# A change to a kernel

A Trainium2 kernel in raw Bass. Each change is traced through the code before it is run; then its result is given, and at the end why.

## The inputs

From the reference program:

~~~python
kernel_name = 'mk_prb_d4_jaxref_r8_775e81'
~~~

The reference program's inputs, by name, type and shape:

~~~text
L0_attn_inputs: float32 [16, 256, 128]
L0_attn_W_in: float32 [128, 512]
L0_attn_K_conv: float32 [4, 1, 256]
L0_attn_b_conv: float32 [256]
L0_attn_W_x: float32 [128, 96]
L0_attn_W_dt: float32 [64, 256]
L0_attn_b_dt: float32 [256]
L0_attn_A_log: float32 [256, 16]
L0_attn_D: float32 [256]
L0_attn_W_out: float32 [256, 128]
L0_attn_b_out: float32 [128]
L0_ffn_norm_weight: float32 [128]
L0_ffn_router_weight: float32 [16, 128]
L0_ffn_router_bias: float32 [16]
L0_ffn_fc1_weight: float32 [12, 512, 128]
L0_ffn_fc1_bias: float32 [12, 512]
L0_ffn_fc2_weight: float32 [12, 128, 512]
L0_ffn_fc2_bias: float32 [12, 128]
L0_ffn_constant_vectors: float32 [2, 128]
L1_attn_Wq: float32 [128, 128]
L1_attn_bq: float32 [128]
L1_attn_Wk: float32 [128, 128]
L1_attn_bk: float32 [128]
L1_attn_Wv: float32 [128, 128]
L1_attn_bv: float32 [128]
L1_attn_Wo: float32 [128, 128]
L1_attn_bo: float32 [128]
L1_ffn_w1: float32 [8, 352, 128]
L1_ffn_w2: float32 [8, 128, 352]
L1_ffn_w3: float32 [8, 352, 128]
L1_ffn_new_w1: float32 [1, 352, 128]
L1_ffn_new_w2: float32 [1, 128, 352]
L1_ffn_new_w3: float32 [1, 352, 128]
L1_ffn_gate_weight: float32 [8, 128]
L1_ffn_new_gate_weight: float32 [1, 128]
L1_ffn_gate_bias: float32 [1]
L2_attn_w_qkv: float32 [128, 384]
L2_attn_b_qkv: float32 [384]
L2_attn_a_q: float32 [8, 16]
L2_attn_b_q: float32 [16, 8]
L2_attn_a_v: float32 [8, 16]
L2_attn_b_v: float32 [16, 8]
L2_attn_w_proj: float32 [128, 128]
L2_attn_b_proj: float32 [128]
L2_ffn_ln_g: float32 [128]
L2_ffn_ln_b: float32 [128]
L2_ffn_attn_w: float32 [128, 128]
L2_ffn_attn_b: float32 [128]
L2_ffn_gate_w: float32 [128, 8]
L2_ffn_w1: float32 [8, 128, 512]
L2_ffn_b1: float32 [8, 512]
L2_ffn_w2: float32 [8, 512, 128]
L2_ffn_b2: float32 [8, 128]
L2_ffn_next_w: float32 [128, 128]
L2_ffn_next_b: float32 [128]
L3_attn_ln_g: float32 [128]
L3_attn_ln_b: float32 [128]
L3_attn_W_in: float32 [128, 640]
L3_attn_b_in: float32 [640]
L3_attn_W_out: float32 [256, 128]
L3_attn_b_out: float32 [128]
L3_attn_gamma_q: float32 [128]
L3_attn_beta_q: float32 [128]
L3_attn_gamma_k: float32 [128]
L3_attn_beta_k: float32 [128]
L3_ffn_wg: float32 [128, 8]
L3_ffn_w1: float32 [8, 128, 512]
L3_ffn_b1: float32 [8, 512]
L3_ffn_w2: float32 [8, 512, 128]
L3_ffn_b2: float32 [8, 128]
~~~

## The kernel

This version passes the check below. Parts that the changes do not touch are left out, as marked.

~~~python
from collections import namedtuple
from contextlib import ExitStack, contextmanager
import concourse.bass as bass
from concourse import mybir
F32 = mybir.dt.float32
BF16 = mybir.dt.bfloat16
I32 = mybir.dt.int32
ALU = mybir.AluOpType
ACT = mybir.ActivationFunctionType
AX_X = mybir.AxisListType.X
P = 128
D = 128
BATCH, T = 16, 256
N = BATCH * T
NT = N // P
QT = T // P
# ... lines 17 to 20 left out
ROW, ID, WEIGHT, BLANKS = D + 2, D, D + 1, 4
TAKEN = -1e30
EXP_CENTRE = 2e-6
DI, DS, DTR, TAPS = 256, 16, 64, 4
DC = DI // P
# ... lines 26 to 36 left out
    def __init__(self, eng, sem, base=0):
        self.eng, self.sem, self.base, self.n = eng, sem, base, 0
# ... lines 39 to 47 left out
def section(nc, title, *names):
    sems = [nc.alloc_semaphore(f"{title}_{n}") for n in names]
    with ExitStack() as ctx:
        def sb(name, shape, dt=F32):
            return ctx.enter_context(nc.sbuf_tensor(f"{title}_{name}", shape, dt))
        yield namedtuple("Section", names + ("sems", "sb"))(*sems, sems, sb)
    nc.clear_and_free_semaphores(sems)
    nc.all_engine_barrier()
def rows(ap):
    return ap.rearrange("p a b -> p (a b)")
# ... lines 58 to 84 left out
def normalise(nc, g, title, src, dst, dst_t, scale_col=None, bias_col=None, pool_job=None,
              router=None, n_exp=0, disp=None, arriving=(), router_scale=None, prefetch=None, second=None, raw=False,
              table=None, beside=None):
    G = 4
    LB = 7
    RAW_ROOTS = 2
    with section(nc, title, "cols_in", "stats_done", "aggr_done", "var_ready", "std_ready", "rstd_step", "xn_ready",
                 "turned", "t_ready", "job_done", "router_in", "router_scaled", "zeroed", "logits_done", "row_in", "r2_step",
                 "r2_sqrt", "xr_ready", "centre_set", "centred", "w_ready", *ROUTE, *MIX) as s:
        W = s.sb("router", [P, max(n_exp, 1)])
# ... lines 95 to 101 left out
        cols = s.sb("norm_cols", [P, 2])
# ... lines 103 to 114 left out
        with nc.Block() as block:
# ... lines 116 to 246 left out
            def _(act):
# ... lines 248 to 261 left out
                for b in range(NT // G):
# ... lines 263 to 266 left out
                    to = dst_t[:, b * G * P:(b + 1) * G * P]
                    if scale_col is not None:
                        nc.scalar.activation(to, g.ps[:, b % LB, :], ACT.Identity, scale=cols[:, 0:1],
                                             bias=cols[:, 1:2]).then_inc(s.t_ready, 1)
# ... lines 271 to 295 left out
    c.step(v.tensor_scalar(var[:], var[:], -0.5, 1.5, ALU.mult, ALU.add))
    c.step(v.tensor_tensor(r2[:], var[:], inv[:], ALU.mult))
# ... lines 298 to 329 stand in the diff
            return 1 if ch == BESIDE + 1 else 7
        def z_bank(ch):
            return 2 if ch == BESIDE + 1 else 4
        def before(ch):
            return ch - 2 if ch == BESIDE + 2 else ch - 1
        def cols(ch):
            return slice(ch * CH, (ch + 1) * CH)
        with nc.Block() as block:
            @block.sync
            def _(sp):
# ... lines 340 to 342 left out
                for dst, src in ((f.a_neg, "m_a_log"), (f.d_col, "m_d"), (f.w_out, "m_w_out")):
                    sp.dma_start(dst[:], t[src]).then_inc(f.scan_in, 16)
                for i in range(2):
                    sp.dma_start(ybuf[NEAR + i:NEAR + i + 1, :], t["f0_const"][1 - i:2 - i, :]).then_inc(s.near_in, 16)
# ... lines 347 to 357 stand in the diff
                job.gpsimd(pool)
                pool.wait_ge(s.r_placed, 1)
                for i in range(SCATTERED_IN_FRONT):
                    if i < SCATTERED_IN_FRONT - NCH + 1:
# ... lines 362 to 366 left out
            def _(pe):
                def chunk(ch):
                    x = g.xn_t[:, cols(ch)]
                    if ch == 0:
                        pe.wait_ge(s.delta_in, 64)
                    elif ch == BESIDE + 1:
# ... lines 373 to 381 stand in the diff
                    if ch == 0:
                        pe.wait_ge(s.r_done, 1)
                    elif ch != BESIDE + 1:
                        pe.wait_ge(s.zb_done, before(ch) + 1)
# ... lines 386 to 411 left out
                chunk(BESIDE + 1)
                steps(BESIDE)
                steps(BESIDE + 1)
                chunk(BESIDE + 2)
# ... lines 416 to 427 stand in the diff
                def exponent(ch):
                    act.wait_ge(s.abs_done, ch + 1)
                    nc.scalar.activation(e[:, :, cols(ch)], e[:, :, cols(ch)], ACT.Exp,
                                         scale=-1.0).then_inc(s.exp_done, 1)
# ... lines 432 to 435 left out
                act.wait_ge(r.bias_in, 32)
                for b in range(BATCH):
                    p = b % 2
                    if b == AT_SIGMOID:
# ... lines 440 to 447 stand in the diff
                    nc.scalar.activation(rows(gate[:, p]), g.ps[:, 2 * p + 1, :], ACT.Silu).then_inc(s.gate_ready, 1)
                    for c in range(DC):
# ... lines 450 to 470 stand in the diff
                    logarithm(ch - 1)
                    if ch == BESIDE:
                        absolute(BESIDE + 2)
                act.wait_ge(f.scan_in, 48)
                nc.scalar.activation(f.a_neg[:], f.a_neg[:], ACT.Exp).then_inc(s.neg_a, 1)
                logarithm(NCH - 1)
            @block.vector
            def _(dve):
                def take(ch):
# ... lines 480 to 499 stand in the diff
                    nc.vector.scalar_tensor_tensor(out=d, in0=d, scalar=0.0, in1=e[:, :, cols(ch)],
                                                   op0=ALU.max, op1=ALU.add).then_inc(s.delta_done, 1)
                job.vector(dve)
                dve.wait_ge(s.b_out_in, 16)
# ... lines 504 to 518 left out
                give(BESIDE + 2)
                for ch in range(2, NCH - 1):
                    finish(ch)
# ... lines 522 to 541 stand in the diff
    TURN, UP0, UP1, DOWN0, DOWN1 = 0, 2, 4, 6, 7
    A_TURN, A_UP0, A_UP1 = 2, 4, 6
    GRP, SLOTS = 4, 4
# ... lines 545 to 578 stand in the diff
        def due(q):
            if q < Q_GATHER:
                return 0
            return min(2 * NT, -(-(q - Q_GATHER + 1) * 2 * NT // (Q_LAST - 4 - Q_GATHER)))
        def combined_at(q):
            return range(due(q - 3) // (2 * GRP), due(q - 2) // (2 * GRP)) if 0 <= q < NQ else range(0)
        last_groups = range(due(NQ - 3) // (2 * GRP), NGRP)
        with nc.Block() as block:
# ... lines 587 to 595 stand in the diff
                    sp.dma_start(ew[:, e % 2], t["f0_packed"][e]).then_inc(ew_in[e % 2], 16)
                def load_tokens(e):
                    if e >= 2:
                        sp.wait_ge(s.turned, e - 1)
                    sp.dma_start(exin[:, e % 2], disp[e * CAP0:(e + 1) * CAP0, :].rearrange("(t p) d -> p t d", p=P)
                                 ).then_inc(ex_in[e % 2], 16)
                def store_result(e):
# ... lines 603 to 617 stand in the diff
                    e = phase(q, DOWN1 + 2)
                    if e is not None:
# ... lines 620 to 640 stand in the diff
                    if n == 0:
                        pool.wait_ge(s.stored, NE * 16)
                    if n % (2 * GRP) == 0 and j >= SLOTS:
                        for choice in range(2):
                            pool.wait_ge(weighted[choice], j - SLOTS + 1)
# ... lines 646 to 669 stand in the diff
                    for n in range(due(q - 1), due(q)):
# ... lines 671 to 721 stand in the diff
                        if e is None:
# ... lines 723 to 747 left out
                    if e is not None and part == 1:
                        pe.wait_ge(ex_in[e % 2], (e // 2 + 1) * 16)
                        if e >= 1:
                            pe.wait_ge(s.act_done, e * FC)
                        for i in range(CT):
# ... lines 753 to 803 stand in the diff
                        act.wait_ge(s.turned, e + 1)
                        if e >= 1:
                            act.wait_ge(s.h_ready, e * FC)
                        nc.scalar.copy(ext[:], g.ps[:, E0_BANK, :]).then_inc(s.xt_ready, 1)
                    for half, offset in ((0, A_UP0), (1, A_UP1)):
# ... lines 809 to 811 left out
                        for f, at in ((2 * half, E0_BANK), (2 * half + 1, E1_BANK)):
# ... lines 813 to 815 left out
                            nc.scalar.activation(eht[:, f, :], g.ps[:, at, :], ACT.Gelu,
                                                 bias=ew[:, e % 2, B1 + f:B1 + f + 1]).then_inc(s.act_done, 1)
                def weigh(j, k):
# ... lines 819 to 821 left out
                    else:
                        act.wait_ge(s.combined, 2 * (j - 1) + k + 1)
                    for i in range(GRP):
                        ins = nc.scalar.activation(g.ps[:, weighted_bank[k], i * D:(i + 1) * D],
# ... lines 826 to 851 stand in the diff
                for j in combined_at(NQ - 1):
                    weigh(j, 1)
# ... lines 854 to 860 stand in the diff
                v.memset(g.ps[:, DA:DA + RING, :].rearrange("p k (n t) -> p (k n) t", t=T)[:, :, 0:1], 0.0
                         ).then_inc(s.zeroed, 1)
                def unit(i):
# ... lines 864 to 882 stand in the diff
                        dve.wait_ge(s.stored, e * 16)
                    v.tensor_tensor(eyo[:], g.ps[:, E1_BANK, :].rearrange("p (t d) -> p t d", d=D),
                                    ew[:, e % 2, None, B2:B2 + D].to_broadcast([P, CT, D]), ALU.add).then_inc(s.y_out, 1)
                def combine(j, k):
                    dve.wait_ge(weighted[k], j + 1)
# ... lines 888 to 907 stand in the diff
                    for k in range(2):
                        combine(j, k)
# ... lines 910 to 916 stand in the diff
        for k in range(top):
            pool.indirect_dma_start(disp, bass.IndirectOffsetOnAxis(ap=r.scat_i[:, k, i:i + 1], axis=0),
                                    src[:, i, :], None, bounds_check=disp.shape[0] - 1,
                                    oob_is_err=False).then_inc(done, 16)
ROUTE = ("r_in", "r_iota", "r_step", "r_shift", "r_exp", "r_chosen", "r_pos", "r_placed", "r_done")
def routing(nc, g, s, sb, t, title, n_exp, top, cap, first, r, banks=(1, 2), scale=None):
    E, K = n_exp, top
    LB, (POS, TOT) = 7, banks
    biased = title in ("route0", "route1")
    bias = r.bias if title == "route0" else sb("bias", [P, E])
# ... lines 927 to 962 left out
        ch = chosen[:].rearrange("p t e -> p (t e)")
# ... lines 964 to 1133 left out
    def load_tokens(sp, j):
        sp.dma_start(xin[:, j % 2, :], disp[j * P:(j + 1) * P, :]).then_inc(x_in[j % 2], 16)
# ... lines 1136 to 1224 left out
        def gated(j):
            if j >= NJ:
                return
            p = j % 2
            dve.wait_ge(s.a_ready, j + 1)
            if j >= 2:
                dve.wait_ge(s.ht_turned, j - 1)
            nc.vector.tensor_tensor(h[:, p, :], g.ps[:, 4 * p + 2, 0:H1], a[:, p, :], ALU.mult).then_inc(s.h_ready, 1)
# ... lines 1233 to 1259 left out
def layer1(nc, g, t, m_out):
    with ExitStack() as c:
# ... lines 1262 to 1266 left out
        disp = nc.dram_tensor("disp1", (TILES1 * P, D), F32, kind="Internal").ap()
        ybuf = nc.dram_tensor("ybuf1", (TILES1 * P, D), F32, kind="Internal").ap()
# ... lines 1269 to 1271 left out
        r.scattered, r.weights_in = m.scattered, m.weights_in
        w13 = c.enter_context(nc.sbuf_tensor("grouped_w13", [P, E1, 2 * H1], F32))
        w2 = c.enter_context(nc.sbuf_tensor("grouped_w2", [P, E1, len(H1_CUTS) * D], F32))
# ... lines 1275 to 1292 left out
def layer3(nc, g, t, out):
    with ExitStack() as c:
# ... lines 1295 to 1298 left out
        disp = nc.dram_tensor("disp3", (E3 * CAP3, ROW), F32, kind="Internal").ap()
        ybuf = nc.dram_tensor("ybuf3", (N, D), F32, kind="Internal").ap()
        r.r2 = c.enter_context(nc.sbuf_tensor("factor3", [P, NT], F32))
        r.row = None
        gated_and_experts(nc, g, t, out, disp, ybuf, r)
def gated_and_experts(nc, g, t, out, disp, ybuf, r):
    EC = EG // P
# ... lines 1306 to 1310 left out
    FIRST = 31
    HELD = 3
    GRP = 4
    NGRP = NT // GRP
    RESULTS = FIRST + NC + 5
    S_BANK, U_BANK, Z_BANK, V_BANK, O_BANK, TY_BANK, H_BANK = 0, 1, 2, 3, 4, 5, 6
# ... lines 1317 to 1323 left out
        bu = s.sb("bu", [P, EC])
# ... lines 1325 to 1332 left out
        ex_in, ew_in, stored = (s.ex_in0, s.ex_in1, s.ex_in2), (s.ew_in0, s.ew_in1), (s.stored0, s.stored1)
# ... lines 1334 to 1377 left out
                def load_tokens(e):
                    if e >= HELD:
                        for p in range(2):
                            sp.wait_ge(stored[p], landed(p, e - HELD + 1))
                    sp.dma_start(exin[:, e % HELD], disp[e * CAP3:(e + 1) * CAP3, :].rearrange("(t p) d -> p t d", p=P)
                                 ).then_inc(ex_in[e % HELD], 16)
# ... lines 1384 to 1664 left out
                def gated(b):
                    dve.wait_ge(s.o_ready, b + 1)
                    dve.wait_ge(s.u_done, b + 1)
                    if b >= 1:
                        dve.wait_ge(s.f_ready, b)
                    vv.tensor_tensor(rows(gt[:]), g.ps[:, O_BANK, :], rows(ut[:, b % 2]), ALU.mult).then_inc(s.g_ready, 1)
# ... lines 1671 to 1727 left out
    CH = 512
    NCH = N // CH
    EARLY, PB = 2, 4
    y = sb("p_y", [P, 2, 2, CH])
    rem = sb("p_rem", [P, 2, 2, CH])
# ... lines 1733 to 1735 left out
        for ch in range(NCH):
# ... lines 1737 to 1747 left out
        for ch in range(NCH - PB, NCH):
# ... lines 1749 to 1751 left out
        for ch in range(NCH):
# ... lines 1753 to 1781 left out
        for ch in range(NCH):
# ... lines 1783 to 1796 left out
        def high(ch):
            act.wait_ge(s.p_yq, ch + 1)
            act.wait_ge(s.p_yk, ch + 1)
            if ch >= PB:
                act.wait_ge(stored[ch % PB], ch // PB * 32)
            nc.scalar.copy(parts[:, ch % PB, 0:6:5], y[:, ch % 2]).then_inc(s.p_high, 1)
# ... lines 1803 to 1807 left out
        for ch in range(NCH):
# ... lines 1809 to 1816 left out
def attention(nc, g, title, prologue, project, wv, bv, wo, bo, q_parts, k_parts, causal, scale, moe=None, disp=None,
              ybuf=None, r=None, dense=None):
    PAIRS = HEADS // 2
# ... lines 1820 to 1822 left out
    RING = 4
# ... lines 1824 to 1826 left out
    W = 3 * P if causal else 2 * T
# ... lines 1828 to 1833 left out
    GRP = 4
    NGRP = NT // GRP
    NCH = N // 512
# ... lines 1837 to 1913 left out
        pr = s.sb("pr", [P, RING, 2, W])
# ... lines 1915 to 2319 left out
def dense_experts(nc, g, s, sb, t):
# ... lines 2321 to 2324 left out
    H_BANK, A_BANK, Y_BANK, T_BANK, Z_BANK = 0, 4, 5, 6, 7
# ... lines 2326 to 2431 left out
    def scalar(act):
# ... lines 2433 to 2442 left out
        def gelu(e, half):
            if e >= 1 and half == 0:
                act.wait_ge(s.f_y, e)
            for f in (2 * half, 2 * half + 1):
                act.wait_ge(s.f_up, e * FC + f + 1)
                nc.scalar.activation(ht[:, f, :], g.ps[:, H_BANK + f, :], ACT.Gelu,
                                     bias=w[:, e % 2, B1 + f:B1 + f + 1]).then_inc(s.f_act, 1)
# ... lines 2450 to 2508 left out
def layer0(nc, g, t, x_in):
    with ExitStack() as l:
        n = (E0 - FIRST_MLP0) * CAP0
# ... lines 2512 to 2522 stand in the diff
        r.w = l.enter_context(nc.sbuf_tensor("w0", [P, 2, NT], F32))
        r.r2 = l.enter_context(nc.sbuf_tensor("factor0", [P, NT], F32))
        r.row = t["f0_norm"].to_broadcast([P, D])
        r.bias = l.enter_context(nc.sbuf_tensor("router_bias0", [P, E0], F32))
        r.bias_in = m.bias_in
        f = Names()
        f.scan_in = m.scan_in
        f.a_neg = l.enter_context(nc.sbuf_tensor("a_neg", [P, DC, DS], F32))
        f.d_col = l.enter_context(nc.sbuf_tensor("d_col", [P, DC], F32))
        f.w_out = l.enter_context(nc.sbuf_tensor("w_out_m", [P, DC, D], F32))
        with ExitStack() as c:
            f.bc = c.enter_context(nc.sbuf_tensor("b_conv", [P, DC], F32))
            f.w = c.enter_context(nc.sbuf_tensor("w_in_sb", [P, 2 * DI], F32))
            f.wk = c.enter_context(nc.sbuf_tensor("w_taps", [P, TAPS, DI], F32))
            def weights(sp):
                sp.dma_start(r.bias[:], t["f0_router_b"].to_broadcast([P, E0])).then_inc(m.bias_in, 16)
                sp.dma_start(f.bc[:], t["m_b_conv"]).then_inc(m.bias_in, 16)
# ... lines 2540 to 2546 stand in the diff
                pool.wait_ge(m.taps_scaled, 1)
# ... lines 2548 to 2555 stand in the diff
            return ctx.enter_context(nc.sbuf_tensor(name, shape, dt))
        g = Names()
        g.ps = ctx.enter_context(nc.psum_tensor("banks", [P, 8, 512], F32))
# ... lines 2559 to 2561 left out
        g.xn_t = sb("xn_t", [P, N])
        g.ident = sb("ident", [P, P])
        g.ident_b = sb("ident_b", [P, P], BF16)
        g.ones_b = sb("ones_b", [P, P], BF16)
        g.before = sb("before", [P, P], BF16)
# ... lines 2567 to 2579 left out
def layouts(i):
    import numpy as np
    def c(a):
        return np.ascontiguousarray(a)
    def cols(a):
        return c(np.asarray(a).reshape(-1, P).T)
    o = {"x": c(np.asarray(i["L0_attn_inputs"]).reshape(N, D))}
    w_x = np.asarray(i["L0_attn_W_x"])
    o["m_w_in"] = c(i["L0_attn_W_in"])
# ... lines 2589 to 2595 stand in the diff
    o["m_d"] = cols(i["L0_attn_D"])
    o["m_w_out"] = c(np.asarray(i["L0_attn_W_out"]).reshape(DC, P, D).transpose(1, 0, 2))
# ... lines 2598 to 2611 left out
    w1, w2, w3, gate = (np.concatenate([np.asarray(i["L1_ffn_" + k]), np.asarray(i["L1_ffn_new_" + k])])
# ... lines 2613 to 2646 left out
    w_in, b_in = np.asarray(i["L3_attn_W_in"]), np.asarray(i["L3_attn_b_in"])
# ... lines 2648 to 2669 left out
~~~

## The check

Each version is built for the chip and then run in the instruction-level simulator with its race detector on. The run must end, and the outputs must be finite and agree with the reference within bounds. A version can fail by a data race, a semaphore race, a deadlock, NaN or inf, wrong values, a read of memory that it has not written, or a refusal by the build. The simulator fills memory that was never written with NaN and refuses most reads of bytes that still belong to an earlier tile. The race detector takes semaphore waits and drains, with what follows from them, as order. Queue order serves between TensorE's matmuls and transposes, except in the row-tile case below; on another engine it does not order a compute instruction's write after an earlier compute instruction's read, whatever the distance. It also counts as data races, when nothing orders them, two engines on one PSUM bank and 32-partition quadrant, reads included; two matmuls from different row tiles of one tiling mode into one bank and quadrant; and two Pool instructions in which different Q7 cores both read or both write the same 16 partitions, the cores being counted from each operand's start partition. A wait on an engine's compute instruction covers its earlier compute instructions. Most reads of SBUF or PSUM bytes last written under another tensor's name are refused, padding included.

## Change 1, to the kernel above

~~~diff
--- before.py
+++ after.py
@@ -298,32 +298,31 @@
 def second_factor(nc, g, dve, step, root, var, std, inv, r2):
     second_variance(nc, g, dve, step, var)
     second_root(nc, dve, step, root, var, std, inv, r2)
-def mamba_front(nc, g, t, u, gate_d, delta, bc3, r, disp, ybuf, scattered, f):
+def mamba_front(nc, g, t, u, gate_d, delta, bc_d, r, disp, ybuf, scattered, f):
     SHIFTS = ((1, 0), (0, -1), (2, 1), (3, 2))
     AT_COUNT, AT_SIGMOID = 3, 3
     CH = 512
     NCH = N // CH
-    KBC = 3 * 2 * DS
     W = 2 * DS
     FROM, BESIDE = 6, 5
     NEAR = (E0 - FIRST_MLP0) * CAP0
     with section(nc, "front", *ROUTE, "xz_ready", "gate_ready", "gate_out0", "gate_out1", "act_done", "biased",
-                 "b_out_in", "near_in", "delta_in", "dt_ready", "dtx_done", "z_ready", "zb_done", "high_done", "rem_done",
-                 "copied", "split_done", "abs_done", "exp_done", "ln_done", "delta_done", "neg_a") as s:
+                 "b_out_in", "near_in", "delta_in", "dt_ready", "dtx_done", "z_ready", "zb_done", "bc_done",
+                 "bc_out0", "bc_out1", "abs_done", "exp_done", "ln_done", "delta_done", "neg_a") as s:
         gate = s.sb("gate", [P, 2, DC, T])
         b_out = s.sb("b_out", [P, D])
         w_dt_in = s.sb("w_dt_in", [P, P])
-        w_bc = s.sb("w_bc", [P, KBC])
+        w_bc = s.sb("w_bc", [P, W])
         w_dt = s.sb("w_dt", [P, DI])
         b_dt = s.sb("b_dt", [P, DC])
         dtx = s.sb("dtx", [P, 2, CH])
-        rem = s.sb("rem", [KBC, 2, CH])
+        bc = s.sb("bc", [W, 2, CH])
         with ExitStack() as early:
             job = routing(nc, g, s, lambda name, shape, dt=F32: early.enter_context(
                 nc.sbuf_tensor(f"route0_{name}", shape, dt)), t, "route0", E0, 2, CAP0, FIRST_MLP0, r, banks=(4, 5),
                 scale=r.r2[:])
         e = s.sb("e", [P, DC, N])
-        gate_out = (s.gate_out0, s.gate_out1)
+        gate_out, bc_out = (s.gate_out0, s.gate_out1), (s.bc_out0, s.bc_out1)
         def dt_bank(ch):
             return 0 if ch == BESIDE + 1 else 6
         def bc_bank(ch):
@@ -347,11 +346,19 @@
                 sp.dma_start(ybuf[NEAR + 2:NEAR + 2 + N, :].rearrange("(t p) d -> p t d", p=P),
                              g.xn[:]).then_inc(s.near_in, 16)
                 sp.dma_start(ybuf[NEAR + 2 + N:NEAR + 3 + N, :], g.zeros[0:1, 0:D]).then_inc(s.near_in, 16)
+                def store_rows(ch):
+                    sp.wait_ge(s.bc_done, ch + 1)
+                    sp.dma_start(bc_d[0, :, cols(ch)], bc[:, ch % 2]).then_inc(bc_out[ch % 2], 16)
                 for b in range(BATCH):
                     sp.wait_ge(s.gate_ready, b + 1)
                     sp.dma_start(gate_d[:, :, b * T:(b + 1) * T], gate[:, b % 2]).then_inc(gate_out[b % 2], 16)
+                    if 0 <= b - FROM - 1 < BESIDE:
+                        store_rows(b - FROM - 1)
+                for ch in range(BESIDE, NCH):
+                    store_rows(ch)
                 for p in range(2):
                     sp.wait_ge(gate_out[p], BATCH // 2 * 16)
+                    sp.wait_ge(bc_out[p], NCH // 2 * 16)
                 sp.wait_ge(s.near_in, 64)
             @block.gpsimd
             def _(pool):
@@ -373,9 +380,9 @@
                         pe.wait_ge(s.act_done, BATCH)
                     else:
                         pe.wait_ge(s.dtx_done, before(ch) + 1)
-                        pe.wait_ge(s.rem_done, before(ch) + 1)
+                        pe.wait_ge(s.bc_done, before(ch) + 1)
                     nc.tensor.matmul(g.ps[:, dt_bank(ch), :], w_dt_in[:], x, start=True, stop=True)
-                    nc.tensor.matmul(g.ps[0:KBC, bc_bank(ch), :], w_bc[:], x, start=True,
+                    nc.tensor.matmul(g.ps[0:W, bc_bank(ch), :], w_bc[:], x, start=True,
                                      stop=True).then_inc(s.dt_ready, 1)
                 def steps(ch):
                     pe.wait_ge(s.dtx_done, ch + 1)
@@ -416,12 +423,6 @@
                 steps(BESIDE + 2)
             @block.scalar
             def _(act):
-                def high(ch):
-                    act.wait_ge(s.dt_ready, ch + 1)
-                    nc.scalar.copy(bc3[:, cols(ch)], g.ps[0:KBC, bc_bank(ch), :]).then_inc(s.high_done, 1)
-                def lower(ch):
-                    act.wait_ge(s.rem_done, ch + 1)
-                    nc.scalar.copy(bc3[0:2 * W, cols(ch)], rem[0:2 * W, ch % 2]).then_inc(s.copied, 1)
                 def absolute(ch):
                     act.wait_ge(s.zb_done, ch + 1)
                     nc.scalar.activation(e[:, :, cols(ch)], delta[:, :, cols(ch)], ACT.Abs).then_inc(s.abs_done, 1)
@@ -440,8 +441,6 @@
                         job.scalar(act)
                     if 0 <= b - FROM - 1 < BESIDE:
                         absolute(b - FROM - 1)
-                    if 0 <= b - FROM < BESIDE:
-                        high(b - FROM)
                     act.wait_ge(s.xz_ready, b + 1)
                     if b >= 2:
                         act.wait_ge(gate_out[p], b // 2 * 16)
@@ -450,21 +449,13 @@
                         ins = nc.scalar.activation(u[:, c, b * T:(b + 1) * T], g.ps[:, 2 * p, c * T:(c + 1) * T],
                                                    ACT.Silu, bias=f.bc[:, c:c + 1])
                     ins.then_inc(s.act_done, 1)
-                    if 0 <= b - FROM < BESIDE:
-                        lower(b - FROM)
                 nc.scalar.preload_act_table_set("natural_log_exp_and_others")
-                high(BESIDE)
                 exponent(0)
-                lower(BESIDE)
-                high(BESIDE + 1)
                 exponent(1)
-                lower(BESIDE + 1)
                 logarithm(0)
                 absolute(BESIDE)
-                high(BESIDE + 2)
                 exponent(2)
                 logarithm(1)
-                lower(BESIDE + 2)
                 absolute(BESIDE + 1)
                 for ch in range(3, NCH):
                     exponent(ch)
@@ -480,20 +471,15 @@
                     dve.wait_ge(s.dt_ready, ch + 1)
                     if ch >= 2:
                         dve.wait_ge(s.z_ready, ch - 1)
-                        dve.wait_ge(s.split_done, ch - 1)
+                        dve.wait_ge(bc_out[ch % 2], ch // 2 * 16)
                     nc.vector.tensor_copy(dtx[:, ch % 2], g.ps[:, dt_bank(ch), :]).then_inc(s.dtx_done, 1)
-                    dve.wait_ge(s.high_done, ch + 1)
-                    nc.vector.tensor_tensor(rem[:, ch % 2], g.ps[0:KBC, bc_bank(ch), :], bc3[:, cols(ch)],
-                                            ALU.subtract).then_inc(s.rem_done, 1)
+                    nc.vector.tensor_copy(bc[:, ch % 2], g.ps[0:W, bc_bank(ch), :]).then_inc(s.bc_done, 1)
                 def give(ch):
                     dve.wait_ge(s.z_ready, ch + 1)
                     for c in range(DC):
                         ins = nc.vector.tensor_scalar(delta[:, c, cols(ch)], g.ps[:, z_bank(ch) + c, :], b_dt[:, c:c + 1],
                                                       None, ALU.add)
                     ins.then_inc(s.zb_done, 1)
-                    dve.wait_ge(s.copied, ch + 1)
-                    low = bc3[W:2 * W, cols(ch)]
-                    nc.vector.tensor_tensor(low, rem[W:2 * W, ch % 2], low, ALU.subtract).then_inc(s.split_done, 1)
                 def finish(ch):
                     dve.wait_ge(s.ln_done, ch + 1)
                     d = delta[:, :, cols(ch)]
@@ -522,20 +508,15 @@
                 dve.wait_ge(s.neg_a, 1)
                 nc.vector.tensor_scalar(f.a_neg[:], f.a_neg[:], -1.0, None, ALU.mult).then_inc(s.neg_a, 1)
                 finish(NCH - 1)
-def state_selection(nc, pool, sel, filled):
-    nc.gpsimd.memset(sel[:], 0.0).then_inc(filled, 1)
-    pool.wait_ge(filled, 1)
-    for q in range(3):
-        v = sel[2 * DS * q:2 * DS * (q + 1), :]
-        nc.gpsimd.affine_select(out=v, in_=v, compare_op=ALU.not_equal, fill=1.0, base=0,
-                                pattern=[[-1, 2 * DS]], channel_multiplier=1).then_inc(filled, 1)
-        pool.wait_ge(filled, q + 2)
-def mamba_scan(nc, g, t, u, gate_d, delta, bc3, sel, disp, ybuf, r, scattered, f):
-    PAIRS = DS // 2
-    NQ = BATCH * PAIRS
+def mamba_scan(nc, g, t, u, gate_d, delta, bc_d, disp, ybuf, r, scattered, f):
+    TT = 2 * T
+    NB = N // TT
+    NQ = NB * DS
     NU = NQ * DC
-    DA, C_BANK, E0_BANK, BO, Y_BANK, E1_BANK = 0, 3, 4, 5, 6, 7
-    RING = 3
+    DA, E0_BANK, BO, E1_BANK = 0, 4, 5, 7
+    Y_BANK = (3, 6)
+    PIECES = TT // P
+    RING, HELD = 3, 4
     NE, CT = E0 - FIRST_MLP0, CAP0 // P
     W2, B1, B2, WN = FC * P, 2 * FC * P, 2 * FC * P + FC, 2 * FC * P + FC + D
     FIRST, SPACING = NT - SCATTERED_IN_FRONT + 3, 6
@@ -545,34 +526,36 @@
     NGRP = NT // GRP
     Q_GATHER = FIRST + SPACING * (NE - 1) + 11
     Q_LAST = NQ - 3
-    SKIP_BY_ACT = Q_GATHER // PAIRS + 1
     names = [f"gathered{j}" for j in range(NGRP)]
-    with section(nc, "scan", *names, "skip_made", "skip_used", "zeroed", "du_ready", "b_ready", "b_copied", "bu_made",
-                 "da_ready", "scan_done", "c_ready", "hc_ready", "sum_done", "yg_ready", "o_ready", "o_taken",
-                 "gate_in0", "gate_in1", "ew_in0", "ew_in1", "ex_in0", "ex_in1", "turned", "xt_ready", "h_ready",
+    with section(nc, "scan", *names, "skip_made", "zeroed", "du_ready", "bu_made",
+                 "da_ready", "scan_done", "hc_ready", "sum_done", "yg_ready", "o_ready", "o_taken",
+                 "gate_in", "b_in0", "b_in1", "b_in2", "b_in3", "c_in0", "c_in1", "c_in2", "c_in3", "ew_in0", "ew_in1", "ex_in0", "ex_in1", "turned", "xt_ready", "h_ready",
                  "act_done", "y_ready", "y_out", "stored", "weighted0", "weighted1", "combined") as s:
         a_neg, d_col, w_out = f.a_neg, f.d_col, f.w_out
-        skip = s.sb("skip", [P, DC, T])
+        d_diag = s.sb("d_diag", [P, DC, P])
         exp_centre = s.sb("exp_centre", [P, 1])
-        du = s.sb("du", [P, 2, DC, T])
-        hc = s.sb("hc", [P, RING, 2, T])
-        yg = s.sb("yg", [P, DC, T])
-        gate = s.sb("gate", [P, 2, DC, T])
+        du = s.sb("du", [P, 2, DC, TT])
+        b_rows = s.sb("b_rows", [P, HELD, TT])
+        c_rows = s.sb("c_rows", [P, HELD, TT])
+        hc = s.sb("hc", [P, RING, TT])
+        yg = s.sb("yg", [P, DC, TT])
+        gate = s.sb("gate", [P, DC, TT])
         ew = s.sb("ew", [P, 2, WN])
         exin = s.sb("exin", [P, 2, CT, D])
         ext = s.sb("ext", [P, CAP0])
         eht = s.sb("eht", [P, FC, CAP0])
         eyo = s.sb("eyo", [P, CT, D])
-        free = g.xn_t[:].rearrange("p (k n t) -> p k n t", n=2, t=T)
-        bu, b_sb, h = free[:, 0:3], free[:, 3:5], free[:, 5:7]
+        free = g.xn_t[:].rearrange("p (k t) -> p k t", t=TT)
+        bu, h = free[:, 0:HELD], free[:, HELD:HELD + 3]
         gb = g.xn[:].rearrange("p (j k i) d -> p j k i d", j=SLOTS, k=2)
         gathered = s.sems[:NGRP]
         weighted, weighted_bank = (s.weighted0, s.weighted1), (E0_BANK, E1_BANK)
-        gate_in, ew_in, ex_in = (s.gate_in0, s.gate_in1), (s.ew_in0, s.ew_in1), (s.ex_in0, s.ex_in1)
-        def bank(i):
-            return g.ps[:, i, :].rearrange("p (n t) -> p n t", t=T)
-        def row(i):
-            return sel[:, i:i + 1].to_broadcast([3 * 2 * DS, P])
+        ew_in, ex_in = (s.ew_in0, s.ew_in1), (s.ex_in0, s.ex_in1)
+        b_in, c_in = (s.b_in0, s.b_in1, s.b_in2, s.b_in3), (s.c_in0, s.c_in1, s.c_in2, s.c_in3)
+        def span(b):
+            return slice(b * TT, (b + 1) * TT)
+        def inner(ap):
+            return ap.rearrange("p (k t) -> p k t", t=T)[:, :, 1:T]
         def phase(q, offset):
             e, rest = divmod(q - FIRST - offset, SPACING)
             return e if rest == 0 and 0 <= e < NE else None
@@ -587,9 +570,24 @@
             @block.sync
             def _(sp):
                 def load_gate(b):
-                    if b >= 2:
-                        sp.wait_ge(s.yg_ready, b - 1)
-                    sp.dma_start(gate[:, b % 2], gate_d[:, :, b * T:(b + 1) * T]).then_inc(gate_in[b % 2], 16)
+                    if b >= 1:
+                        sp.wait_ge(s.yg_ready, b * DC)
+                    sp.dma_start(gate[:], gate_d[:, :, span(b)]).then_inc(s.gate_in, 16)
+                def load_b(q):
+                    if q >= NQ:
+                        return
+                    b, n = divmod(q, DS)
+                    if q >= HELD:
+                        sp.wait_ge(s.bu_made, (q - HELD + 1) * DC)
+                    sp.dma_start(b_rows[:, q % HELD], bc_d[:, n, span(b)].to_broadcast([P, TT])).then_inc(b_in[q % HELD], 16)
+                def load_c(q):
+                    if q >= NQ:
+                        return
+                    b, n = divmod(q, DS)
+                    if q >= HELD:
+                        sp.wait_ge(s.hc_ready, (q - HELD + 1) * DC)
+                    sp.dma_start(c_rows[:, q % HELD], bc_d[:, DS + n, span(b)].to_broadcast([P, TT])
+                                 ).then_inc(c_in[q % HELD], 16)
                 def load_weights(e):
                     if e >= 2:
                         sp.wait_ge(s.y_ready, e - 1)
@@ -603,15 +601,20 @@
                     sp.wait_ge(s.y_out, e + 1)
                     sp.dma_start(ybuf[e * CAP0:(e + 1) * CAP0, :].rearrange("(t p) d -> p t d", p=P),
                                  eyo[:]).then_inc(s.stored, 16)
+                for q in range(HELD):
+                    load_b(q)
+                    load_c(q)
                 load_gate(0)
-                load_gate(1)
                 load_weights(0)
                 load_weights(1)
-                sp.wait_ge(scattered, 2 * NT * 16)
-                load_tokens(0)
-                load_tokens(1)
                 for q in range(NQ):
-                    b, pr = divmod(q, PAIRS)
+                    b, n = divmod(q, DS)
+                    load_b(q + HELD)
+                    load_c(q + HELD)
+                    if q == FIRST - 2:
+                        sp.wait_ge(scattered, 2 * NT * 16)
+                        load_tokens(0)
+                        load_tokens(1)
                     e = phase(q, TURN + 1)
                     if e is not None and e + 2 < NE:
                         load_tokens(e + 2)
@@ -620,21 +623,14 @@
                         store_result(e)
                         if e + 2 < NE:
                             load_weights(e + 2)
-                    if b >= 1 and pr == 2 and b + 1 < BATCH:
-                        load_gate(b + 1)
+                    if b >= 1 and n == 2:
+                        load_gate(b)
             @block.gpsimd
             def _(pool):
                 nc.gpsimd.memset(exp_centre[:], EXP_CENTRE).then_inc(s.zeroed, 1)
-                def inputs(b):
-                    to = slice(b * T, (b + 1) * T)
-                    nc.gpsimd.tensor_tensor(du[:, b % 2], delta[:, :, to], u[:, :, to], ALU.mult).then_inc(s.du_ready, 1)
-                def skip_term(b):
-                    if b >= 1:
-                        pool.wait_ge(s.skip_used, b)
-                    for c in range(DC):
-                        ins = nc.gpsimd.tensor_scalar(skip[:, c, :], u[:, c, b * T:(b + 1) * T], d_col[:, c:c + 1], None,
-                                                      ALU.mult)
-                    ins.then_inc(s.skip_made, 1)
+                def inputs(b, c):
+                    nc.gpsimd.tensor_tensor(du[:, b % 2, c], delta[:, c, span(b)], u[:, c, span(b)],
+                                            ALU.mult).then_inc(s.du_ready, 1)
                 def fetch(n):
                     i, k = divmod(n, 2)
                     j = i // GRP
@@ -646,24 +642,21 @@
                     pool.indirect_dma_start(gb[:, j % SLOTS, k, i % GRP, :], None, ybuf,
                                             bass.IndirectOffsetOnAxis(ap=r.rows_i[:, k, i:i + 1], axis=0),
                                             bounds_check=ybuf.shape[0] - 1, oob_is_err=False).then_inc(gathered[j], 16)
-                inputs(0)
-                skip_term(0)
+                for c in range(DC):
+                    inputs(0, c)
                 for q in range(NQ):
-                    b, pr = divmod(q, PAIRS)
-                    if pr == 0:
-                        pool.wait_ge(s.du_ready, b + 1)
-                    pool.wait_ge(s.b_copied, q + 1)
+                    b, n = divmod(q, DS)
+                    if n == 0:
+                        pool.wait_ge(s.du_ready, (b + 1) * DC)
+                    pool.wait_ge(b_in[q % HELD], (q // HELD + 1) * 16)
                     for c in range(DC):
                         i = q * DC + c
-                        if i >= RING:
-                            pool.wait_ge(s.scan_done, i - RING + 1)
-                        nc.gpsimd.tensor_tensor(bu[:, i % RING], b_sb[:, q % 2],
-                                                du[:, b % 2, c:c + 1, :].to_broadcast([P, 2, T]),
+                        if i >= HELD:
+                            pool.wait_ge(s.scan_done, i - HELD + 1)
+                        nc.gpsimd.tensor_tensor(bu[:, i % HELD], b_rows[:, q % HELD], du[:, b % 2, c],
                                                 ALU.mult).then_inc(s.bu_made, 1)
-                    if pr == 3 and b + 1 < BATCH:
-                        inputs(b + 1)
-                    if pr == 5 and b + 1 < SKIP_BY_ACT:
-                        skip_term(b + 1)
+                    if n in (5, 9) and b + 1 < NB:
+                        inputs(b + 1, (n - 5) // 4)
                     if q < NT - SCATTERED_IN_FRONT:
                         i = SCATTERED_IN_FRONT + q
                         scatter(nc, pool, scattered, g.xn, disp, r, 2, range(i, i + 1))
@@ -671,51 +664,29 @@
                         fetch(n)
             @block.tensor
             def _(pe):
-                def spread_b(q):
-                    if q >= NQ:
-                        return
-                    b, pr = divmod(q, PAIRS)
-                    if q >= 1:
-                        pe.wait_ge(s.b_copied, q)
-                    if b >= 1 and pr == 4:
-                        pe.wait_ge(s.o_taken, b)
-                    for n in range(2):
-                        ins = nc.tensor.matmul(bank(BO)[:, n, :], row(2 * pr + n), bc3[:, b * T:(b + 1) * T],
-                                               start=True, stop=True)
-                    ins.then_inc(s.b_ready, 1)
-                def spread_c(q):
-                    b, pr = divmod(q, PAIRS)
-                    if q >= 1:
-                        pe.wait_ge(s.hc_ready, 2 * q)
-                    for n in range(2):
-                        ins = nc.tensor.matmul(bank(C_BANK)[:, n, :], row(DS + 2 * pr + n),
-                                               bc3[:, b * T:(b + 1) * T], start=True, stop=True)
-                    ins.then_inc(s.c_ready, 1)
-                def skip_term(b):
+                def skip_term(b, c):
                     if b >= 1:
-                        pe.wait_ge(s.yg_ready, b)
-                    pe.wait_ge(s.skip_made, b + 1)
-                    nc.tensor.matmul(g.ps[:, Y_BANK, :], g.ident[:], rows(skip[:]), start=True,
-                                     stop=False).then_inc(s.skip_used, 1)
+                        pe.wait_ge(s.yg_ready, (b - 1) * DC + c + 1)
+                    if b == 0 and c == 0:
+                        pe.wait_ge(s.skip_made, DC)
+                    nc.tensor.matmul(g.ps[:, Y_BANK[c], :], d_diag[:, c, :], u[:, c, span(b)], start=True, stop=False)
                 def sum_states(i):
                     q, c = divmod(i, DC)
                     pe.wait_ge(s.hc_ready, i + 1)
-                    for n in range(2):
-                        ins = nc.tensor.matmul(bank(Y_BANK)[:, c, :], g.ident[:], hc[:, i % RING, n, :], start=False,
-                                               stop=(i % (PAIRS * DC) == PAIRS * DC - 1 and n == 1))
-                    ins.then_inc(s.sum_done, 1)
-                def project(b, ahead):
-                    pe.wait_ge(s.yg_ready, b + 1)
-                    if ahead < NQ:
-                        pe.wait_ge(s.b_copied, ahead)
-                    else:
-                        pe.wait_ge(s.combined, 2 * NGRP)
-                    for k in range(QT):
-                        out = g.ps[:, BO, k * D:(k + 1) * D]
-                        for c in range(DC):
-                            nc.tensor.matmul(out, yg[:, c, k * P:(k + 1) * P], w_out[:, c, :], start=(c == 0), stop=False)
-                        ins = nc.tensor.matmul(out, g.ident[:], g.x[:, b * QT + k, :], start=False, stop=True)
-                    ins.then_inc(s.o_ready, 1)
+                    nc.tensor.matmul(g.ps[:, Y_BANK[c], :], g.ident[:], hc[:, i % RING], start=False,
+                                     stop=(q % DS == DS - 1)).then_inc(s.sum_done, 1)
+                def project(b, k):
+                    if k == 0:
+                        pe.wait_ge(s.yg_ready, (b + 1) * DC)
+                        if b >= 1:
+                            pe.wait_ge(s.o_taken, b)
+                        if b == NB - 1:
+                            pe.wait_ge(s.combined, 2 * NGRP)
+                    out = g.ps[:, BO, k * D:(k + 1) * D]
+                    for c in range(DC):
+                        nc.tensor.matmul(out, yg[:, c, k * P:(k + 1) * P], w_out[:, c, :], start=(c == 0), stop=False)
+                    nc.tensor.matmul(out, g.ident[:], g.x[:, b * PIECES + k, :], start=False,
+                                     stop=True).then_inc(s.o_ready, 1)
                 def expert(q, part):
                     for half, offset in ((0, DOWN0), (1, DOWN1)):
                         e = phase(q, offset)
@@ -753,51 +724,35 @@
                             ins = nc.tensor.transpose(g.ps[:, E0_BANK, i * P:(i + 1) * P], exin[:, e % 2, i, :],
                                                       g.ident[:])
                         ins.then_inc(s.turned, 1)
-                spread_b(0)
-                spread_b(1)
                 for q in range(NQ):
-                    b, pr = divmod(q, PAIRS)
-                    spread_c(q)
+                    b, n = divmod(q, DS)
+                    if n == 1:
+                        skip_term(b, 1)
                     if q >= 1:
                         sum_states(2 * q - 1)
-                    if b >= 1 and pr == 3:
-                        spread_b(q + 1)
-                    elif not (b >= 1 and pr == 2):
-                        spread_b(q + 2)
                     expert(q, 0)
-                    if pr == 0:
-                        skip_term(b)
+                    if n == 0:
+                        skip_term(b, 0)
                     sum_states(2 * q)
-                    if b >= 1 and pr == 2:
-                        project(b - 1, q + 2)
-                    if b >= 1 and pr == 3:
-                        spread_b(q + 2)
+                    if b >= 1 and 2 <= n < 2 + PIECES:
+                        project(b - 1, n - 2)
                     expert(q, 1)
                 sum_states(NU - 1)
-                project(BATCH - 1, NQ)
+                for k in range(PIECES):
+                    project(NB - 1, k)
             @block.scalar
             def _(act):
                 act.wait_ge(s.zeroed, 2)
                 def decay(i):
                     q, c = divmod(i, DC)
-                    b, pr = divmod(q, PAIRS)
+                    b, n = divmod(q, DS)
                     if i >= RING:
                         act.wait_ge(s.scan_done, i - RING + 1)
-                    for n in range(2):
-                        state = 2 * pr + n
-                        ins = nc.scalar.activation(bank(DA + i % RING)[:, n, 1:T], delta[:, c, b * T + 1:(b + 1) * T],
-                                                   ACT.Exp, scale=a_neg[:, c, state:state + 1], bias=exp_centre[:])
-                    ins.then_inc(s.da_ready, 1)
-                def copy_b(q):
-                    if q >= NQ:
-                        return
-                    act.wait_ge(s.b_ready, q + 1)
-                    if q >= 2:
-                        act.wait_ge(s.bu_made, (q - 1) * DC)
-                    nc.scalar.copy(rows(b_sb[:, q % 2]), g.ps[:, BO, :]).then_inc(s.b_copied, 1)
+                    nc.scalar.activation(inner(g.ps[:, DA + i % RING, :]), inner(delta[:, c, span(b)]), ACT.Exp,
+                                         scale=a_neg[:, c, n:n + 1], bias=exp_centre[:]).then_inc(s.da_ready, 1)
                 def take_out(b):
-                    act.wait_ge(s.o_ready, b + 1)
-                    nc.scalar.copy(rows(g.x[:, b * QT:(b + 1) * QT, :]), g.ps[:, BO, 0:QT * D]).then_inc(s.o_taken, 1)
+                    act.wait_ge(s.o_ready, (b + 1) * PIECES)
+                    nc.scalar.copy(rows(g.x[:, b * PIECES:(b + 1) * PIECES, :]), g.ps[:, BO, :]).then_inc(s.o_taken, 1)
                 def expert(q):
                     e = phase(q, A_TURN)
                     if e is not None:
@@ -826,26 +781,20 @@
                                                    gb[:, j % SLOTS, k, i, :], ACT.Copy,
                                                    scale=r.w[:, k, j * GRP + i:j * GRP + i + 1])
                     ins.then_inc(weighted[k], 1)
-                def skip_term(b):
-                    act.wait_ge(s.skip_used, b)
-                    for c in range(DC):
-                        ins = nc.scalar.activation(skip[:, c, :], u[:, c, b * T:(b + 1) * T], ACT.Copy,
-                                                   scale=d_col[:, c:c + 1])
-                    ins.then_inc(s.skip_made, 1)
-                copy_b(0)
+                def skip_scale(c):
+                    nc.scalar.activation(d_diag[:, c, :], g.ident[:], ACT.Copy,
+                                         scale=d_col[:, c:c + 1]).then_inc(s.skip_made, 1)
                 for q in range(NQ):
-                    b, pr = divmod(q, PAIRS)
+                    b, n = divmod(q, DS)
                     decay(2 * q)
-                    if pr == 5 and SKIP_BY_ACT <= b + 1 < BATCH:
-                        skip_term(b + 1)
-                    if not (b >= 1 and pr == 3):
-                        copy_b(q + 1)
+                    if q == 0:
+                        for c in range(DC):
+                            skip_scale(c)
                     for j in combined_at(q - 1):
                         weigh(j, 1)
                     decay(2 * q + 1)
-                    if b >= 1 and pr == 3:
+                    if b >= 1 and n == 2 + PIECES:
                         take_out(b - 1)
-                        copy_b(q + 1)
                     expert(q)
                     for j in combined_at(q):
                         weigh(j, 0)
@@ -854,7 +803,7 @@
                 for j in last_groups:
                     for k in range(2):
                         weigh(j, k)
-                take_out(BATCH - 1)
+                take_out(NB - 1)
             @block.vector
             def _(dve):
                 v = nc.vector
@@ -864,19 +813,21 @@
                     q, c = divmod(i, DC)
                     dve.wait_ge(s.da_ready, i + 1)
                     dve.wait_ge(s.bu_made, i + 1)
-                    v.tensor_tensor_scan(rows(h[:, i % 2]), g.ps[:, DA + i % RING, :], rows(bu[:, i % RING]), 0.0,
+                    v.tensor_tensor_scan(h[:, i % 3], g.ps[:, DA + i % RING, :], bu[:, i % HELD], 0.0,
                                          ALU.mult, ALU.add).then_inc(s.scan_done, 1)
                     dve.wait_ge(s.scan_done, i + 1)
-                    dve.wait_ge(s.c_ready, q + 1)
+                    if c == 0:
+                        dve.wait_ge(c_in[q % HELD], (q // HELD + 1) * 16)
                     if i >= RING:
                         dve.wait_ge(s.sum_done, i - RING + 1)
-                    v.tensor_tensor(hc[:, i % RING], h[:, i % 2], bank(C_BANK), ALU.mult).then_inc(s.hc_ready, 1)
-                def gated(b):
-                    dve.wait_ge(s.sum_done, (b + 1) * PAIRS * DC)
-                    dve.wait_ge(gate_in[b % 2], (b // 2 + 1) * 16)
-                    if b >= 1:
-                        dve.wait_ge(s.o_ready, b)
-                    v.tensor_tensor(yg[:], bank(Y_BANK), gate[:, b % 2], ALU.mult).then_inc(s.yg_ready, 1)
+                    v.tensor_tensor(hc[:, i % RING], h[:, i % 3], c_rows[:, q % HELD], ALU.mult).then_inc(s.hc_ready, 1)
+                def gated(b, c):
+                    dve.wait_ge(s.sum_done, ((b + 1) * DS - 1) * DC + c + 1)
+                    if c == 0:
+                        dve.wait_ge(s.gate_in, (b + 1) * 16)
+                        if b >= 1:
+                            dve.wait_ge(s.o_ready, b * PIECES)
+                    v.tensor_tensor(yg[:, c], g.ps[:, Y_BANK[c], :], gate[:, c], ALU.mult).then_inc(s.yg_ready, 1)
                 def take_result(e):
                     dve.wait_ge(s.y_ready, e + 1)
                     if e >= 1:
@@ -888,20 +839,22 @@
                     n = 2 * j + k
                     if n:
                         dve.wait_ge(s.combined, n)
-                    dve.wait_ge(s.o_taken, min((j + 1) * GRP // QT, BATCH - 1))
+                    dve.wait_ge(s.o_taken, min((j + 1) * GRP // PIECES, NB - 1))
                     xs = rows(g.x[:, j * GRP:(j + 1) * GRP, :])
                     v.tensor_tensor(xs, g.ps[:, weighted_bank[k], :], xs, ALU.add).then_inc(s.combined, 1)
                 for q in range(NQ):
-                    b, pr = divmod(q, PAIRS)
+                    b, n = divmod(q, DS)
                     unit(2 * q)
-                    if b >= 1 and pr == 0:
-                        gated(b - 1)
+                    if b >= 1 and n == 0:
+                        gated(b - 1, 0)
                     e = phase(q, DOWN1 + 1)
                     if e is not None:
                         take_result(e)
                     for j in combined_at(q - 1):
                         combine(j, 0)
                     unit(2 * q + 1)
+                    if b >= 1 and n == 0:
+                        gated(b - 1, 1)
                     for j in combined_at(q - 1):
                         combine(j, 1)
                 for j in combined_at(NQ - 1):
@@ -910,7 +863,8 @@
                 for j in last_groups:
                     for k in range(2):
                         combine(j, k)
-                gated(BATCH - 1)
+                for c in range(DC):
+                    gated(NB - 1, c)
 SCATTERED_IN_FRONT = 28
 def scatter(nc, pool, done, src, disp, r, top, tiles=range(NT)):
     for i in tiles:
@@ -2512,11 +2466,10 @@
         disp = nc.dram_tensor("disp0", (n, D), F32, kind="Internal").ap()
         ybuf = nc.dram_tensor("ybuf0", (n + 2 + N + 1, D), F32, kind="Internal").ap()
         gate_d = nc.dram_tensor("gate0", (P, DC, N), F32, kind="Internal").ap()
-        m = l.enter_context(section(nc, "moe0", "sel_set", "scattered", "taps_in", "taps_scaled", "scan_in", "bias_in"))
+        bc_d = nc.dram_tensor("states0", (1, 2 * DS, N), F32, kind="Internal").ap()
+        m = l.enter_context(section(nc, "moe0", "scattered", "taps_in", "taps_scaled", "scan_in", "bias_in"))
         u = l.enter_context(nc.sbuf_tensor("u", [P, DC, N], F32))
         delta = l.enter_context(nc.sbuf_tensor("delta", [P, DC, N], F32))
-        bc3 = l.enter_context(nc.sbuf_tensor("bc3", [3 * 2 * DS, N], BF16))
-        sel = l.enter_context(nc.sbuf_tensor("state_sel", [3 * 2 * DS, 2 * DS], BF16))
         r = Names()
         r.rows_i = l.enter_context(nc.sbuf_tensor("rows0", [P, 2, NT], I32))
         r.scat_i = l.enter_context(nc.sbuf_tensor("places0", [P, 2, NT], I32))
@@ -2540,7 +2493,6 @@
                 sp.dma_start(f.w[:], t["m_w_in"]).then_inc(m.taps_in, 16)
                 sp.dma_start(f.wk[:], t["m_taps"].to_broadcast([P, TAPS, DI])).then_inc(m.taps_in, 16)
             def pool_job(pool, done):
-                state_selection(nc, pool, sel, m.sel_set)
                 pool.wait_ge(m.taps_in, 32)
                 nc.gpsimd.tensor_tensor(f.wk[:], f.w[:, None, 0:DI].to_broadcast([P, TAPS, DI]), f.wk[:],
                                         ALU.mult).then_inc(m.taps_scaled, 1)
@@ -2548,8 +2500,8 @@
             normalise(nc, g, "norm0", g.x, g.xn, g.xn_t, arriving=x_in, router=t["f0_router"], n_exp=E0,
                       router_scale=t["f0_norm_col"], disp=disp, prefetch=weights, pool_job=pool_job,
                       second=r)
-            mamba_front(nc, g, t, u, gate_d, delta, bc3, r, disp, ybuf, m.scattered, f)
-        mamba_scan(nc, g, t, u, gate_d, delta, bc3, sel, disp, ybuf, r, m.scattered, f)
+            mamba_front(nc, g, t, u, gate_d, delta, bc_d, r, disp, ybuf, m.scattered, f)
+        mamba_scan(nc, g, t, u, gate_d, delta, bc_d, disp, ybuf, r, m.scattered, f)
 def program(nc, t, out):
     with ExitStack() as ctx:
         def sb(name, shape, dt=F32):
@@ -2589,7 +2541,7 @@
     o["m_taps"] = c(np.asarray(i["L0_attn_K_conv"])[:, 0, :][None])
     o["m_b_conv"] = cols(i["L0_attn_b_conv"])
     o["m_w_dt_in"] = c(np.pad(w_x[:, :DTR], ((0, 0), (0, P - DTR))))
-    o["m_w_bc"] = c(np.concatenate([w_x[:, DTR:]] * 3, axis=1))
+    o["m_w_bc"] = c(w_x[:, DTR:])
     o["m_w_dt"] = c(np.pad(np.asarray(i["L0_attn_W_dt"]), ((0, P - DTR), (0, 0))))
     o["m_b_dt"] = cols(i["L0_attn_b_dt"])
     o["m_a_log"] = c(np.asarray(i["L0_attn_A_log"]).reshape(DC, P, DS).transpose(1, 0, 2))
~~~

### Trace

1. Hunks in order.
 - Front header: `bc` [32,2,512] replaces `rem`; `w_bc` narrows to 32 columns; semaphores `bc_done`, `bc_out0/1` appear.
 - Front SP: `store_rows` writes `bc_d`.
 - Front PE: waits `bc_done`; matmul output is `0:W`.
 - Front ACT: `high` and `lower` go.
 - Front DVE: `take` copies dt and bc banks; the tail of `give` goes.
 - Scan header: TT=512, NB=8, NQ=128, NU=256; banks DA 0-2, Y (3,6), E0 4, BO 5, E1 7; `b_rows`, `c_rows`, `d_diag`, single `gate`.
 - Scan SP, Pool, PE, ACT, DVE: loads of rows, `inputs(b, c)`, `skip_term(b, c)`, `project(b, k)`, `inner`, `h[:, i % 3]`, `gated(b, c)`.
 - Layer 0 and layouts: `bc_d` added; `bc3`, `sel`, `sel_set` removed; `m_w_bc` is one copy.

2. Can front `bc` be overwritten under a store? `take(ch)` waits `bc_out[ch % 2], ch // 2 * 16`: take(2) needs 16 (store 0), take(7) needs 48 on parity 1 (stores 1, 3, 5). Store ch+2 is issued only after `bc_done` ch+3, hence after that wait, so no count mixes two flights. The final wait is 64 = 4 stores of 16 per parity.

3. Does the SP loop cycle? Stores 0..4 follow gates b=7..11. take(2) needs store 0, hence `gate_ready` 8, hence ACT b=7, which runs absolute(0), needing give(0). Old take(2) waited `split_done` 1, so give(0) precedes it on DVE. The same holds for take(3) with give(1), and take(4) with give(2). The old `lower(0)` in ACT b=6 shows take(0) can finish before b=7. The PE placement of chunks 0..5 is left out; the printed old waits are consistent with no cycle.

4. Removed front waits: `high_done`, `copied`, `split_done`, `rem_done` all guarded `bc3`, `rem` or the bc bank. The bc bank is now read only by DVE, after `dt_ready`, and rewritten after `bc_done` of `before(ch)`. `dtx` still has `z_ready`. `e` is still reached through `zb_done`, which follows the PE wait on `r_done`.

5. Space in scan. Old changed tiles: 2+4+6+2+4 = 18 KiB. New: d_diag 1, du 8, b_rows 8, c_rows 8, hc 6, yg 4, gate 4 = 39 KiB. Less 8 KiB for `bc3`, growth is about 13 KiB. Known residents: u and delta 64, x, xn, xn_t 48, expert tiles about 25 (if FC=4), so about 176 KiB against about 208. Some global tiles are left out, so no total is closed.

6. Row loads. `bc_d[:, n, span(b)]` is [1,512], broadcast to 128 partitions; a source may repeat. Slot q%4: load q=4 waits `bu_made` 2, which is q=0 consumed; q=127 waits 248 = q=123 consumed. C rows use `hc_ready` likewise. Consumers wait 16, 32, ... on one semaphore per slot, so increments cannot be confused. `bc_d` itself was completed before the front section ended.

7. Pool. `du[:, 1]` for batch 1 is first written at n=5, no reader earlier. For batch 2 it overwrites batch 0's slot at q=21; Pool queue order does not cover that write after read. At i=35 (q=17) Pool waited `scan_done` 32, and scan 31 waited `bu_made` 32, batch 0's last read. `bu` slot i%4 waits scan i-4. `du_ready` (b+1)*2 matches two increments per batch.

8. DVE `h[:, i % 3]`: scan i overwrites what product i-3 read. The wait on scan i-1, issued after product i-3, covers it. `hc` waits `sum_done` i-2, i.e. sum i-3 done.

9. Decay: `inner` skips columns 0 and 256, zeroed once in banks 0-2, so both 256-token sequences restart. ACT waits `zeroed` 2. Values stay zero since only ACT writes, inside 1:T.

10. Y banks at q=16b. DVE: unit(32b), gated(b-1,0) needing `sum_done` 32b-1, unit(32b+1), gated(b-1,1) needing 32b. PE: sum(32b-1) on bank 6, skip(b,0) after `yg_ready` 2b-1, sum(32b). Next q: skip(b,1) after 2b, then sum(32b+1). Order holds and DVE never meets PE on one bank. `start=True` stands alone in each bank. `d_diag` is waited with `skip_made` 2.

11. Gate: load_gate(b) waits `yg_ready` 2b at q=16b+2, after gated(b-1,1) at q=16b; gated(b,0) waits (b+1)*16. SP's `load_c(q+4)` needs only units up to q. At q=5 SP waits for scatters that Pool issues at q=0..3; tokens are needed at q=7.

12. BO: project(b,0) waits `o_taken` b; pieces at n=2..5; take_out at n=6 with `o_ready` (b+1)*4. `yg` rewrite waits `o_ready` 4b.

13. Does combine meet a later take_out? combine(j) waits `o_taken` min(j+1, 7). take_out(6) is ACT q=118, after decay(237), which needs scan 234, DVE q=117. So combine(6,0), placed after the first unit of its q, must sit at q≥117. Its q follows `due`, which depends on NE, left out. With NE=12: Q_GATHER=84, span 37, group 6 is due at 115, so combine is at q=118: closed. With NE=8 it would be q=115 and would hang. CAP0=512 (one bank in `ext` copy) and 2*4096 assignments fit E0=16; the four non-MLP experts (two const, copy, zero) then give NE=12. The old code needed q≥114, which excludes only NE≤6. For j=7 combine is at q=123, after `o_taken` 7 is reachable.

14. Last trip: project(7,0) waits `combined` 16, whose combines need only `o_taken` 7; gated(7) comes after them on DVE and needs `o_ready` 28. No cycle.

15. Values: state n uses `a_neg[..., n]`, row n for B and DS+n for C, from `w_x[:, DTR:]`. fp32 rows replace three bf16 parts. D·u through a diagonal matmul keeps the sum.

16. Weighing: no printed line shows a certain fault. The riskiest place is combine(6,0) against take_out(6), closed only if NE≥10, as the capacity suggests; next is SBUF growth. The riskiest new access is the `bc` reuse, closed by `dve.wait_ge(bc_out[ch % 2], ch // 2 * 16)`. The forecast is a pass, with deadlock as the runner-up.

Verdict before the run: it passes the check (chance of passing: 74 in 100).

### Result

The version passed the check. It also gave the right result on a Trainium2 chip.

## Why change 1 passed

A near version deadlocked:

~~~text
DeadlockException: Deadlock detected!
simulate(): machine quiescent with 24 timeline(s) still parked — deadlock:
  core 0 I-1116: parked on SemWait { wait: SyncWait { sync_type: semaphore, id: 130, ant_name: Some("front_zb_done"), wait_mode: sem_ge_imm, wait_value: Some(8), wait_reg: None }, receive_overhead_ns: 8 }
  core 0 I-1287: parked on SemWait { wait: SyncWait { sync_type: semaphore, id: 133, ant_name: Some("front_bc_out1"), wait_mode: sem_ge_imm, wait_value: Some(48), wait_reg: None }, receive_overhead_ns: 7 }
[cut]
~~~

From that version to this one:

~~~diff
--- before.py
+++ after.py
@@ -355,5 +355,5 @@
                     if 0 <= b - FROM - 1 < BESIDE:
                         store_rows(b - FROM - 1)
-                for ch in range(BATCH - FROM - 1, NCH):
+                for ch in range(BESIDE, NCH):
                     store_rows(ch)
                 for p in range(2):
~~~

The tight place is the front ring of two `bc` buffers. `take(ch)` may refill one only after `dve.wait_ge(bc_out[ch % 2], ch // 2 * 16)`, so every store must really be issued. The SP loop over b issues stores 0 to 4, at b = 7 to 11. `for ch in range(BESIDE, NCH)` then issues 5, 6 and 7. Each parity gets four stores, 64, which is also the final wait. `take(7)` needs 48 on parity 1: stores 1, 3 and 5.

The near version looped over `range(BATCH - FROM - 1, NCH)`, which is `range(9, 8)` and empty. Parity 1 stopped at 32 from stores 1 and 3. `take(6)` still passed, with 48 from stores 0, 2 and 4, but `take(7)` parked: the message names `front_bc_out1` with wait value 48. `give(7)` on the same engine then never ran, so `front_zb_done` never reached 8, the other printed wait; its waiter is likely `absolute(7)`. The rule comes from the code: a wait value must be matched by increments actually issued. The message confirms it. The near version was not run on a chip. The version shown passed the simulator and gave the right result on a chip.

The trace in hindsight. The forecast was right. Step 2 decided it: take(7) needs 48, from stores 1, 3 and 5, and 64 per parity at the end. It assumed the tail stores without quoting `for ch in range(BESIDE, NCH)`, the very line the near version got wrong; step 3 traced only stores 0 to 4. Step 3 rested on the left-out placement of PE chunks, step 5 on unprinted resident tiles, and step 13 on a guess of NE = 12. The pass settles these three doubts: no front cycle, the tiles fit, and `combine(6, 0)` does not wait for a `take_out(6)` it blocks. On the recount that last needs NE of at least 10, as step 16 says.

To carry over. When a store is split between a main loop and a tail loop and later refills wait on its semaphore, evaluate both ranges and check that every index is issued exactly once, up to the last wait value.
